# A change to a kernel

A Trainium2 kernel in Tile for eight cores. Each change is traced through the code before it is run; then its result is given, and at the end why.

## The inputs

From the reference program:

~~~python
kernel_name = 'mk_macaron_d1_jaxref_r4_3e321f'
_drawn_inputs = setup_float32
def setup_float32(seed: int=0):
    np.random.seed(seed)
    _w = jnp.asarray
    def _L0_attn_setup():
        import jax, jax.numpy as jnp
        import numpy as np
        D_MODEL = 256
        N_HEADS = 16
        K_TOP = 64
        D_HEAD = D_MODEL // N_HEADS
        key = jax.random.key(0)
        ks = jax.random.split(key, 9)
        B, L = (8, 1024)
        bound = 1.0 / np.sqrt(D_MODEL)
        lin = lambda k: jax.random.uniform(k, (D_MODEL, D_MODEL), jnp.float32, -bound, bound)
        vec = lambda k: jax.random.uniform(k, (D_MODEL,), jnp.float32, -bound, bound)
        return {'query': jax.random.normal(ks[0], (B, L, D_MODEL), jnp.float32), 'Wq': lin(ks[1]), 'bq': vec(ks[2]), 'Wk': lin(ks[3]), 'bk': vec(ks[4]), 'Wv': lin(ks[5]), 'bv': vec(ks[6]), 'Wo': lin(ks[7]), 'bo': vec(ks[8])}
    _L0_attn_in = _L0_attn_setup()
    def _L0_ffn_setup():
        import jax, jax.numpy as jnp
        import numpy as np
        B, S, H, E = (2, 2048, 256, 8)
        SCALE = 0.5
        key = jax.random.key(0)
        k1, k2 = jax.random.split(key)
        x = jax.random.normal(k1, (B, S, H), dtype=jnp.float32)
        gate_w = jax.random.normal(k2, (E, H), dtype=jnp.float32) * 0.02
        coeff = SCALE * (1.0 + 0.05 * jnp.arange(E, dtype=jnp.float32))
        expert_w = coeff[:, None, None] * jnp.eye(H, dtype=jnp.float32)
        return {'x': x, 'gate_w': gate_w, 'expert_w': expert_w}
    _L0_ffn_in = _L0_ffn_setup()
    _d = {'L0_attn_query': _L0_attn_in['query'], 'L0_attn_Wq': _L0_attn_in['Wq'], 'L0_attn_bq': _L0_attn_in['bq'], 'L0_attn_Wk': _L0_attn_in['Wk'], 'L0_attn_bk': _L0_attn_in['bk'], 'L0_attn_Wv': _L0_attn_in['Wv'], 'L0_attn_bv': _L0_attn_in['bv'], 'L0_attn_Wo': _L0_attn_in['Wo'], 'L0_attn_bo': _L0_attn_in['bo'], 'L0_ffn_gate_w': _L0_ffn_in['gate_w'], 'L0_ffn_expert_w': _L0_ffn_in['expert_w']}
    _x0 = _d['L0_attn_query']
    _d['L0_attn_query'] = jax.random.normal(jax.random.fold_in(jax.random.key(0), 1), (16, 1024, 256), dtype=_x0.dtype)
    del _x0
    return _d
def setup_float32(seed=0):
    import zlib
    import numpy as np
    out = dict(_drawn_inputs(seed))
    spreads = {}
    factors = {'L0_attn_Wq': 5.775,
     'L0_attn_bq': 7.62,
     'L0_attn_Wk': 8.0,
     'L0_attn_bk': 8.0,
     'L0_attn_Wv': 8.0,
     'L0_attn_bv': 7.388,
     'L0_attn_Wo': 4.629,
     'L0_attn_bo': 2.874}
    for name, (base, spread) in spreads.items():
        noise = np.random.default_rng([zlib.crc32(name.encode()), seed]).standard_normal(out[name].shape)
        drawn = base * np.exp(spread * noise) if base else spread * noise
        out[name] = jnp.asarray(drawn.astype(out[name].dtype))
    for name, factor in factors.items():
        out[name] = (out[name] * factor).astype(out[name].dtype)
    return out
def setup_inputs():
    return {k: jnp.asarray(v).astype(jnp.bfloat16) for k, v in setup_float32(0).items()}
~~~

## The kernel

This version passes the check below. Lines that stand in the diff are not repeated here, as marked.

~~~python
import numpy as np
import concourse.bass as bass
import concourse.tile as tile
from concourse import mybir
from concourse.libnrt import (
    PhysicalAddress,
    get_dma_mask_from_physical,
    logical_to_physical_core_id,
)
F32 = mybir.dt.float32
F16 = mybir.dt.float16
BF16 = mybir.dt.bfloat16
ALU = mybir.AluOpType
ACTF = mybir.ActivationFunctionType
AX = mybir.AxisListType
P = 128
L = 1024
D = 256
E = 8
NS = 8
NF = 258
TOPK = 64
QS = 1.0 / 256.0
BIG = 1.0e30
LO_IDX = [0, 1, 4, 5, 8, 9, 12, 13, 16]
def input_shard_spec():
    return {"L0_attn_query": (("core_a", "core_b", "hbm"), None, None)}
def _tokens():
    p = np.arange(P)
    tok = np.zeros((NS, P), np.int64)
    for j in range(4):
        tok[j] = 4 * p + j
        tok[4 + j] = 512 + 4 * p + j
    return tok
def _constants():
    tok = _tokens()
    two_pi = 2.0 * np.pi / L
    fe = np.full(NF, -1, np.int64)
    fo = np.full(NF, -1, np.int64)
    fe[:257] = 2 * np.arange(257)
    fo[:256] = 2 * np.arange(256) + 1
    allf = np.arange(513)
    fw = np.zeros((P, 17, NF))
    for j in range(4):
        n = tok[j].copy()
        ang_e = two_pi * np.outer(n, np.where(fe < 0, 0, fe))
        ang_o = two_pi * np.outer(n, np.where(fo < 0, 0, fo))
        ce = np.cos(ang_e) * (fe >= 0)
        co = np.cos(ang_o) * (fo >= 0)
        se = -np.sin(ang_e) * (fe >= 0)
        so = -np.sin(ang_o) * (fo >= 0)
        ang = two_pi * np.outer(n, allf)
        co[:, 256] = np.cos(ang).sum(1) / 513.0
        so[:, 256] = -np.sin(ang).sum(1) / 513.0
        if j == 0:
            ce[0] = (fe >= 0) * 1.0
            co[0] = 0.0
            co[0, 256] = 514.0 / 2 / 513.0
            se[0] = 0.0
            so[0] = 0.0
        fw[:, j * 4 + 0] = ce
        fw[:, j * 4 + 1] = co
        fw[:, j * 4 + 2] = se
        fw[:, j * 4 + 3] = so
    fw[0, 16, :256] = 1.0
    fw[0, 16, 256] = 512.0 / 2 / 513.0
    iv = np.zeros((P, 8, NS * P))
    tt = tok.reshape(-1)
    for c in range(8):
        g = c % 4
        f = 2 * (128 * (g % 2) + np.arange(P)) + (1 if g >= 2 else 0)
        ang = two_pi * np.outer(f, tt)
        if c < 4:
            w = np.where(f == 0, 1.0, 2.0)[:, None]
            iv[:, c] = w * np.cos(ang)
        else:
            m = -2.0 * np.sin(ang)
            if g == 0:
                m[0] = np.where(tt % 2 == 0, 1.0, -1.0)
            iv[:, c] = m
    fwl = fw[:, LO_IDX] - fw[:, LO_IDX].astype(np.float16).astype(np.float64)
    gs = np.zeros((P, 2, 2, 64))
    ex = np.zeros((P, 2, 2, P))
    for m in range(2):
        for par in range(2):
            for c in range(P):
                r = par * 32 + 8 * m + c // 16
                gs[c, m, par, r] = 1.0
                ex[r, m, par, c] = 1.0
    ident = np.eye(P)
    flip = ident[::-1]
# ... lines 92 to 99 stand in the diff
        sw[r, 64 + (r + 32) % 64] = 1.0
    return small.astype(np.float16), iv.reshape(P, -1).astype(np.float16), sw.astype(np.float32)
def kernel(tc: tile.TileContext, ins: dict, outs: list) -> None:
    nc = tc.nc
    x = ins["L0_attn_query"]
    out = outs[0]
    small_np, iv_np, sw_np = _constants()
    small_d = nc.inline_tensor(small_np, name="c_small")
    iv_d = nc.inline_tensor(iv_np, name="c_iv")
    sw_d = nc.inline_tensor(sw_np, name="c_sw")
    NSM = small_np.shape[1]
    from contextlib import ExitStack
    with ExitStack() as es:
        ec = es.enter_context
        cp = ec(tc.tile_pool(name="consts", bufs=1))
        dp = ec(tc.tile_pool(name="dram", bufs=2, space=bass.MemoryType.DRAM))
        wk = ec(tc.tile_pool(name="work", bufs=2))
        w1 = ec(tc.tile_pool(name="work1", bufs=1))
        sm = ec(tc.tile_pool(name="small", bufs=3))
        pT = ec(tc.tile_pool(name="pT", bufs=1, space=bass.MemoryType.PSUM))
        pF = ec(tc.tile_pool(name="pF", bufs=2, space=bass.MemoryType.PSUM))
# ... lines 121 to 191 stand in the diff
        gc = cp.tile([E, D], F32, name="gc")
        nc.vector.tensor_scalar(gc[:], gw[:], gmean[:], None, ALU.add)
        gh = cp.tile([E, 2, D], BF16, name="gh")
        nc.vector.tensor_copy(gh[:, 0, :], gc[:])
        nc.vector.tensor_tensor(gh[:, 1, :], gc[:], gh[:, 0, :], ALU.subtract)
        gt = cp.tile([P, 2, 2, E], BF16, name="gt")
        ptg = pT.tile([P, 2, 2, E], BF16, tag="pt")
        for k in range(2):
# ... lines 200 to 226 stand in the diff
            mv = sm.tile([P, 4, 2], F32, tag="bnmv")
            for s in range(4):
# ... lines 229 to 243 stand in the diff
                        nc.tensor.transpose(pt[:, k, s * P:(s + 1) * P], src[:, hh * 4 + s, k * P:(k + 1) * P], idt)
                nc.scalar.copy(xT[:, :, hh * 512:(hh + 1) * 512], pt[:])
                mv, rs = stats(src, hh)
                hr = sm.tile([P, 4], F32, tag="hr")
                hs = sm.tile([P, 4], F32, tag="hs")
                hb = sm.tile([P, 4], F32, tag="hb")
                nc.vector.tensor_scalar_mul(hr[:], rs[:], 0.5)
                nc.vector.tensor_scalar(hs[:], rs[:], 0.5, 1.0, ALU.mult, ALU.add)
                nc.vector.scalar_tensor_tensor(hb[:], mv[:, :, 0], -0.5, rs[:], ALU.mult, ALU.mult)
# ... lines 253 to 259 stand in the diff
                        for v in range(2):
                            nc.tensor.matmul(ps[:, s, :], lhsT=xT[:, k, o:o + P], rhs=gt[:, k, v, :],
                                             start=(k == 0 and v == 0), stop=(k == 1 and v == 1))
                mx = sm.tile([P, 4, 1], F32, tag="mx")
                oh = sm.tile([P, 4, E], F32, tag="oh")
                oh16 = sm.tile([P, 2, 4, E], F16, tag="oh16")
                nc.vector.tensor_reduce(mx[:], ps[:], axis=AX.X, op=ALU.max)
                nc.vector.tensor_tensor(oh[:], ps[:], mx[:].broadcast_to([P, 4, E]), ALU.is_ge)
                nc.vector.tensor_tensor(oh[:], oh[:], ewt[:].unsqueeze(1).broadcast_to([P, 4, E]), ALU.mult)
                nc.vector.tensor_reduce(mx[:], oh[:], axis=AX.X, op=ALU.max)
                nc.vector.tensor_tensor(oh16[:, 0], oh[:], mx[:].broadcast_to([P, 4, E]), ALU.is_equal)
# ... lines 271 to 303 stand in the diff
                mv, rs = stats(x1, hh)
                nb = sm.tile([P, 4], F32, tag="hb")
                nc.vector.scalar_tensor_tensor(nb[:], mv[:, :, 0], -1.0, rs[:], ALU.mult, ALU.mult)
                for s in range(4):
                    nc.scalar.activation(xn[:, PAIR[hh * 4 + s], :], x1[:, hh * 4 + s, :], ACTF.Identity,
                                         bias=nb[:, s:s + 1], scale=rs[:, s:s + 1])
            x1h = w1.tile([P, 4, D], F16, tag="x1h")
            nc.gpsimd.tensor_copy(x1h[:], x1[:, 4:8, :])
            S32 = w1.tile([P, 4, D], F32, tag="S32")
            S = w1.tile([P, 4, D], F16, tag="S")
            Sl = w1.tile([P, 4, D], F16, tag="Sl")
            Dl = w1.tile([P, 4, D], F16, tag="Dl")
            nc.gpsimd.tensor_tensor(S32[:], xn[:, 0:4, :], xn[:, 4:8, :], ALU.add)
            nc.vector.tensor_tensor(S[:], xn[:, 0:4, :], xn[:, 4:8, :], ALU.add)
            nc.gpsimd.tensor_tensor(Sl[:], S32[:], S[:], ALU.subtract)
            nc.vector.tensor_tensor(Dl[:], xn[:, 0:4, :], xn[:, 4:8, :], ALU.subtract)
            D32 = w1.tile([P, D], F32, tag="D32")
            D0l = w1.tile([P, D], F16, tag="D0l")
            nc.gpsimd.tensor_tensor(D32[:], xn[:, 0, :], xn[:, 4, :], ALU.subtract)
            nc.gpsimd.tensor_tensor(D0l[:], D32[:], Dl[:, 0, :], ALU.subtract)
            FT, FL = [], []
            for m in range(2):
                ft = w1.tile([P, 2, 2, NF], F16, tag=f"ft{m}")
                fl = w1.tile([P, 2, NF], F16, tag=f"fl{m}")
                cs = slice(m * P, (m + 1) * P)
                for ri in range(2):
                    pa = pA.tile([P, 2, 512], F32, tag="pa")
                    for par in range(2):
                        mms = []
                        for j in range(4):
                            a = j * 4 + ri * 2 + par
                            if ri == 1:
                                mms.append((Dl[:, j, cs], fw[:, a, :]))
                            else:
                                mms.append((S[:, j, cs], fw[:, a, :]))
                                mms.append((S[:, j, cs], fwl[:, LO_IDX.index(a), :]))
                                mms.append((Sl[:, j, cs], fw[:, a, :]))
                        if ri == 0 and par == 1:
                            mms.append((Dl[:, 0, cs], fw[:, 16, :]))
                            mms.append((Dl[:, 0, cs], fwl[:, 8, :]))
                            mms.append((D0l[:, cs], fw[:, 16, :]))
                        for i, (l, r) in enumerate(mms):
                            nc.tensor.matmul(pa[:, par, 0:NF], lhsT=l, rhs=r, start=(i == 0), stop=(i == len(mms) - 1))
                    nc.scalar.copy(ft[:, ri], pa[:, :, 0:NF])
                    if ri == 0:
                        nc.vector.tensor_tensor(fl[:], pa[:, :, 0:NF], ft[:, 0], ALU.subtract)
                FT.append(ft)
                FL.append(fl)
            def proj(w, bi, m, ri):
                pa = pA.tile([P, 2, 512], F32, tag="pa")
                for par in range(2):
                    mms = [(wq[w][:, k, m * P:(m + 1) * P], FT[k][:, ri, par, :]) for k in range(2)]
                    if ri == 0 and w != "v":
                        mms += [(wq[w][:, k, m * P:(m + 1) * P], FL[k][:, par, :]) for k in range(2)]
                    for i, (l, r) in enumerate(mms):
                        nc.tensor.matmul(pa[:, par, 0:NF], lhsT=l, rhs=r, start=(i == 0), stop=(i == len(mms) - 1 and ri == 1))
                    if ri == 0:
                        if par == 0:
                            nc.tensor.matmul(pa[:, 0, 0:2], lhsT=brow[:, bi, m * P:(m + 1) * P], rhs=bpat[:, 0, :],
                                             start=False, stop=True)
                        else:
                            nc.tensor.matmul(pa[:, 1, 256:258], lhsT=brow[:, bi, m * P:(m + 1) * P], rhs=bm[:, 0:2],
                                             start=False, stop=True)
                return pa
            pe_ = pS.tile([64, NF], F32, tag="ps")
            Qs, qim = [], []
            mags = []
            for m in range(2):
                pr = proj("q", 0, m, 0)
                qs = w1.tile([P, 2, NF], F32, tag=f"qs{m}")
                nc.scalar.activation(qs[:], pr[:, :, 0:NF], ACTF.Copy, scale=QS)
                Qs.append(qs)
                pi = proj("q", 0, m, 1)
                qi = sm.tile([P, 1], F32, tag="qi")
                nc.vector.tensor_copy(qi[:], pi[:, 1, 256:257])
                qim.append(qi)
# ... lines 380 to 389 stand in the diff
                    nc.tensor.matmul(pe_[:], lhsT=gs[:, m, par, :], rhs=mags[m][:, par, :],
                                     start=(m == 0 and par == 0), stop=(m == 1 and par == 1))
            en = w1.tile([64, NF], F32, tag="en")
            nc.vector.tensor_copy(en[:], pe_[:])
            nc.vector.memset(en[0:64, 257:258], -1.0)
            nc.vector.memset(en[32:64, 256:257], -1.0)
            prods = []
            for m in range(2):
                pk = proj("k", 1, m, 0)
                pd = wk.tile([P, 2, NF], F32, tag="pd")
                nc.vector.tensor_tensor(pd[:], pk[:, :, 0:NF], Qs[m][:], ALU.mult)
                prods.append(pd)
            psc = pS.tile([64, NF], F32, tag="ps")
            for m in range(2):
                for par in range(2):
                    nc.tensor.matmul(psc[:], lhsT=gs32[:, m, par, :], rhs=prods[m][:, par, :],
                                     start=(m == 0 and par == 0), stop=(m == 1 and par == 1))
            sc = w1.tile([64, NF], F32, tag="sc")
            nc.scalar.copy(sc[:], psc[:])
            V = []
            for m in range(2):
                pv = proj("v", 2, m, 0)
                v = w1.tile([P, 2, NF], F16, tag=f"v{m}")
                nc.scalar.copy(v[:], pv[:, :, 0:NF])
                V.append(v)
            vals = sm.tile([64, TOPK], F32, tag="vals")
            cur = en
            for r in range(TOPK // 8):
                nc.vector.max(vals[:, r * 8:r * 8 + 8], cur[:])
                if r < TOPK // 8 - 1:
                    nxt = wk.tile([64, NF], F32, tag="enw")
                    nc.vector.match_replace(nxt[:], vals[:, r * 8:r * 8 + 8], cur[:], -2.0)
                    cur = nxt
            pw = pS.tile([64, TOPK], F32, tag="ps")
            nc.tensor.matmul(pw[:], lhsT=sw[:, 0:64], rhs=vals[:], start=True, stop=True)
            mrg = sm.tile([64, TOPK], F32, tag="mrg")
            thr = sm.tile([64, 1], F32, tag="thr")
            nc.vector.tensor_copy(mrg[:], pw[:])
            mr2 = sm.tile([64, TOPK], F32, tag="mr2")
            nc.vector.tensor_tensor(mr2[:], vals[:], rev(mrg[:]), ALU.max)
            nc.vector.tensor_reduce(thr[:], mr2[:], axis=AX.X, op=ALU.min)
            nm = w1.tile([P, NF], F16, tag="nm")
            at = w1.tile([P, NF], F16, tag="at")
            nc.gpsimd.memset(nm[64:128, :], 0.0)
            nc.gpsimd.memset(at[64:128, :], 0.0)
            pen = w1.tile([64, NF], F32, tag="pen")
            nc.vector.tensor_scalar(pen[:], en[:], thr[:], -BIG, ALU.is_lt, ALU.mult)
            nc.vector.tensor_scalar(nm[0:64, :], en[:], thr[:], None, ALU.is_lt)
            nc.vector.tensor_tensor(pen[:], pen[:], sc[:], ALU.add)
            gm = sm.tile([64, 2], F32, tag="gm")
            nc.vector.tensor_reduce(gm[:, 0:1], pen[:], axis=AX.X, op=ALU.max)
            pg = pS.tile([64, 1], F32, tag="ps")
            nc.tensor.matmul(pg[:], lhsT=sw[:, 0:64], rhs=gm[:, 0:1], start=True, stop=True)
            csc = (1.0 / QS) / (16.0 ** 0.5 + 1e-8)
            nc.vector.tensor_tensor(gm[:, 1:2], gm[:, 0:1], pg[:], ALU.max)
            gb = sm.tile([64, 1], F32, tag="gb")
            nc.vector.tensor_scalar_mul(gb[:], gm[:, 1:2], -csc)
            exv = w1.tile([64, NF], F32, tag="exv")
            sr = sm.tile([64, 1], F32, tag="sr")
            nc.scalar.activation(exv[:], pen[:], ACTF.Exp, bias=gb[:], scale=csc, accum_out=sr[:])
            pz = pS.tile([64, 1], F32, tag="ps")
            nc.tensor.matmul(pz[:], lhsT=sw[:, 64:128], rhs=sr[:], start=True, stop=True)
            zi = sm.tile([64, 1], F32, tag="zi")
            nc.vector.reciprocal(zi[:], pz[:])
            nc.vector.tensor_scalar(at[0:64, :], exv[:], zi[:], None, ALU.mult)
            OF = []
            for m in range(2):
                pat = pA.tile([P, 2, 512], F32, tag="pa")
                for par in range(2):
                    nc.tensor.matmul(pat[:, par, 0:NF], lhsT=ex[:, m, par, :], rhs=at[:], start=True, stop=True)
                t1 = wk.tile([P, 2, NF], F16, tag="t1")
                nc.vector.tensor_tensor(t1[:], pat[:, :, 0:NF], V[m][:], ALU.mult)
                pnm = pA.tile([P, 2, 512], F32, tag="pa")
                for par in range(2):
                    nc.tensor.matmul(pnm[:, par, 0:NF], lhsT=ex[:, m, par, :], rhs=nm[:], start=True, stop=True)
                qr = sm.tile([P, 1], F32, tag="qr")
                nc.vector.tensor_scalar_mul(qr[:], Qs[m][:, 1, 256:257], 1.0 / QS)
                of = w1.tile([P, 2, 2, NF], F16, tag=f"of{m}")
                nc.vector.scalar_tensor_tensor(of[:, 0], pnm[:, :, 0:NF], qr[:], t1[:], ALU.mult, ALU.add)
                nc.scalar.activation(of[:, 1], pnm[:, :, 0:NF], ACTF.Copy, scale=qim[m][:])
                nc.vector.tensor_copy(of[:, 1, 0, 0:1], of[:, 0, 0, 256:257])
                OF.append(of)
            Z = w1.tile([P, 8, D], F16, tag="Z")
            for c2 in range(4):
                pz2 = pF.tile([P, 2, D], F32, tag="py")
                for i in range(2):
                    c = c2 * 2 + i
                    ri, par, hf = c // 4, (c % 4) // 2, c % 2
                    for k in range(2):
                        nc.tensor.matmul(pz2[:, i, :], lhsT=OF[k][:, ri, par, hf * P:(hf + 1) * P], rhs=wq["o"][:, k, :],
                                         start=(k == 0), stop=(k == 1 and c != 0))
                    if c == 0:
                        nc.tensor.matmul(pz2[:, i, :], lhsT=opat[:], rhs=brow[:, 3, :], start=False, stop=True)
                nc.scalar.activation(Z[:, c2 * 2:c2 * 2 + 2, :], pz2[:], ACTF.Copy, scale=1.0 / 1024.0)
            for sp in range(4):
                py = pF.tile([P, 2, D], F32, tag="py")
                for s2 in range(2):
                    s = sp * 2 + s2
                    for c in range(8):
                        nc.tensor.matmul(py[:, s2, :], lhsT=iv[:, c, s * P:(s + 1) * P], rhs=Z[:, c, :],
                                         start=(c == 0), stop=(c == 7 and s < 4))
                    if s >= 4:
                        nc.tensor.matmul(py[:, s2, :], lhsT=(flip0 if s == 4 else flip), rhs=x1h[:, s - 4, :], start=False, stop=True)
                if sp < 2:
                    nc.vector.tensor_tensor(x2[:, sp * 2:sp * 2 + 2, :], py[:], x1[:, sp * 2:sp * 2 + 2, :], ALU.add)
                else:
                    nc.scalar.copy(x2[:, sp * 2:sp * 2 + 2, :], py[:])
        x1s, x2s, x3s = [], [], []
        for b in range(2):
# ... lines 499 to 531 stand in the diff
def gather(tc, nc, x3, rb):
    with tc.collective(replica_groups=[list(range(8))], shared_outs=[rb[:]], sems=1, alternate_barrier_sems=True) as cc:
        (recv,) = cc.sems
        masks = {}
        for arm in tc.SwitchCoreId([mybir.EngineType.Pool], n=128):
            lg = arm.logical
            r = lg % 8
# ... lines 539 to 550 stand in the diff
~~~

## The check

Each version is built for the chip and then run in the instruction-level simulator with its race detector on. The run must end, and the outputs must be finite and agree with the reference within bounds. A version can fail by a data race, a semaphore race, a deadlock, NaN or inf, wrong values, a read of memory that it has not written, or a refusal by the build. The simulator fills memory that was never written with NaN and refuses most reads of bytes that still belong to an earlier tile. Tile gives a tile its slot at its first write; tiles of one tag take their slots in the order in which the code first writes them, while other ready work may be reordered; a deadlock over slots is found when the kernel is built. The race detector takes semaphore waits and drains, with what follows from them, as order. Queue order serves between TensorE's matmuls and transposes, except in the row-tile case below; on another engine it does not order a compute instruction's write after an earlier compute instruction's read, whatever the distance. It also counts as data races, when nothing orders them, two engines on one PSUM bank and 32-partition quadrant, reads included; two matmuls from different row tiles of one tiling mode into one bank and quadrant; and two Pool instructions in which different Q7 cores both read or both write the same 16 partitions, the cores being counted from each operand's start partition. A wait on an engine's compute instruction covers its earlier compute instructions. Most reads of SBUF or PSUM bytes last written under another tensor's name are refused, padding included.

## Change 1, to the kernel above

~~~diff
--- before.py
+++ after.py
@@ -92,8 +92,10 @@
     flip0 = np.zeros((P, P))
     for p in range(P):
         flip0[(P - p) % P, p] = 1.0
-    small = np.concatenate([fw.reshape(P, -1), fwl.reshape(P, -1), gs.reshape(P, -1), ex.reshape(P, -1), flip, flip0, ident], axis=1)
-    sw = np.zeros((64, 128))
+    small = np.concatenate([ident, flip, flip0, gs.reshape(P, -1), ex.reshape(P, -1), fw.reshape(P, -1), fwl.reshape(P, -1)], axis=1)
+    sw = np.zeros((64, 132))
+    for r in range(32):
+        sw[32 + r, 128 + r // 8] = 1.0
     for r in range(64):
         sw[r, (r + 32) % 64] = 1.0
         sw[r, 64 + r] = 1.0
@@ -121,71 +123,77 @@
         pA = ec(tc.tile_pool(name="pA", bufs=2, space=bass.MemoryType.PSUM))
         pS = ec(tc.tile_pool(name="pS", bufs=1, space=bass.MemoryType.PSUM))
         small = cp.tile([P, NSM], F16, name="smallc")
-        NFW = 26 * NF
-        ident = small[:, NSM - P:NSM]
+        C0 = 3 * P
+        C1 = C0 + 256 + 512
+        C2 = C1 + 17 * NF
+        ident = small[:, 0:P]
+        flip = small[:, P:2 * P]
+        flip0 = small[:, 2 * P:C0]
+        gs = small[:, C0:C0 + 256].rearrange("p (m q r) -> p m q r", m=2, q=2)
+        ex = small[:, C0 + 256:C1].rearrange("p (m q r) -> p m q r", m=2, q=2)
+        fw = small[:, C1:C2].rearrange("p (a f) -> p a f", f=NF)
+        fwl = small[:, C2:NSM].rearrange("p (a f) -> p a f", f=NF)
         xin, xraw = [], []
         for b in range(2):
-            t = cp.tile([P, NS, D], BF16, name=f"xin{b}")
-            nc.sync.dma_start(out=t[:, 0:4, :], in_=x[b, 0:512, :].rearrange("(p i) c -> p i c", i=4))
-            tr = cp.tile([P, 4, D], BF16, name=f"xraw{b}")
-            nc.sync.dma_start(out=tr[:], in_=x[b, 512:1024, :].rearrange("(p i) c -> p i c", i=4))
-            xraw.append(tr)
-            if b == 0:
-                nc.scalar.dma_start(out=small[:, NFW:NSM], in_=small_d[:, NFW:NSM])
-            xin.append(t)
+            xin.append(cp.tile([P, NS, D], BF16, name=f"xin{b}"))
+            xraw.append(cp.tile([P, 4, D], BF16, name=f"xraw{b}"))
+        def load_x(b):
+            nc.sync.dma_start(out=xin[b][:, 0:4, :], in_=x[b, 0:512, :].rearrange("(p i) c -> p i c", i=4))
+            nc.scalar.dma_start(out=xraw[b][:], in_=x[b, 512:1024, :].rearrange("(p i) c -> p i c", i=4))
         gw = cp.tile([E, D], BF16, name="gw")
         nc.sync.dma_start(out=gw[:], in_=ins["L0_ffn_gate_w"][:, :])
-        wld = wk.tile([P, E, 2, D], BF16, tag="mk", name="wld")
-        nc.sync.dma_start(out=wld[:], in_=ins["L0_ffn_expert_w"][:, :, :].rearrange("e (t p) h -> p e t h", p=P))
+        nc.scalar.dma_start(out=small[:, 0:C0], in_=small_d[:, 0:C0])
+        load_x(0)
+        wld = w1.tile([P, E, 2, D], BF16, tag="xn", name="wld")
+        sw = cp.tile([64, 132], F32, name="sw")
+        nc.sync.dma_start(out=sw[:], in_=sw_d[:, :])
+        for q in range(2):
+            nc.sync.dma_start(out=wld[:, q * 4:q * 4 + 4], in_=ins["L0_ffn_expert_w"][q * 4:q * 4 + 4, :, :].rearrange("e (t p) h -> p e t h", p=P))
+        load_x(1)
         wq = {}
         for nm in ("q", "k", "v", "o"):
-            t = cp.tile([P, 2, D], BF16, name=f"w{nm}")
-            nc.gpsimd.dma_start(out=t[:], in_=ins[f"L0_attn_W{nm}"][:, :].rearrange("(k p) c -> p k c", p=P))
-            wq[nm] = t
+            wq[nm] = cp.tile([P, 2, D], BF16, name=f"w{nm}")
         brow = cp.tile([P, 4, D], BF16, name="brow")
-        nc.vector.memset(brow[:], 0.0)
-        for i, nm in enumerate(("q", "k", "v", "o")):
-            nc.gpsimd.dma_start(out=brow[0:1, i, :], in_=ins[f"L0_attn_b{nm}"][:].rearrange("(a c) -> a c", a=1))
-        nc.scalar.dma_start(out=small[:, 0:NFW], in_=small_d[:, 0:NFW])
-        sw = cp.tile([64, 128], F32, name="sw")
-        nc.scalar.dma_start(out=sw[:], in_=sw_d[:, :])
         iv = cp.tile([P, 8, NS * P], F16, name="iv")
-        nc.scalar.dma_start(out=iv[:], in_=iv_d[:, :].rearrange("p (c n) -> p c n", c=8))
-        fwa = small[:, 0:NFW].rearrange("p (a f) -> p a f", f=NF)
-        fw = fwa[:, 0:17]
-        fwl = fwa[:, 17:26]
-        o1 = NFW
-        gs = small[:, o1:o1 + 256].rearrange("p (m q r) -> p m q r", m=2, q=2)
-        o1 += 256
-        ex = small[:, o1:o1 + 512].rearrange("p (m q r) -> p m q r", m=2, q=2)
-        o1 += 512
-        flip = small[:, o1:o1 + P]
-        flip0 = small[:, o1 + P:o1 + 2 * P]
+        nc.gpsimd.memset(brow[:], 0.0)
+        def late_loads():
+            nc.sync.dma_start(out=small[:, C1:C2], in_=small_d[:, C1:C2])
+            nc.sync.dma_start(out=small[:, C2:NSM], in_=small_d[:, C2:NSM])
+            for nm in ("q", "k", "v", "o"):
+                nc.sync.dma_start(out=wq[nm][:], in_=ins[f"L0_attn_W{nm}"][:, :].rearrange("(k p) c -> p k c", p=P))
+            for i, nm in enumerate(("q", "k", "v", "o")):
+                nc.sync.dma_start(out=brow[0:1, i, :], in_=ins[f"L0_attn_b{nm}"][:].rearrange("(a c) -> a c", a=1))
+            nc.sync.dma_start(out=small[:, C0:C1], in_=small_d[:, C0:C1])
+            for q in range(2):
+                nc.sync.dma_start(out=iv[:, q * 4:q * 4 + 4], in_=iv_d[:, q * 4096:(q + 1) * 4096].rearrange("p (c n) -> p c n", c=4))
+        epst = cp.tile([P, 4], F32, name="epst")
+        nc.gpsimd.memset(epst[:], -0.5)
+        ewt = cp.tile([P, E], F32, name="ewt")
+        for e in range(E):
+            nc.gpsimd.memset(ewt[:, e:e + 1], float(E - e))
+        sel = cp.tile([P, 72], BF16, name="sel")
+        nc.gpsimd.memset(sel[:], 0.0)
+        nc.gpsimd.memset(sel[:, 39:71].rearrange("p (s e) -> p s e", e=E)[:, :, 0:1], 1.0)
+        ohTs = []
+        for i in range(4):
+            t = cp.tile([P, P], F16, name=f"ohT{i}")
+            nc.gpsimd.memset(t[64:P, :], 0.0)
+            ohTs.append(t)
+        sblk = cp.tile([P, 4, D], F16, name="sblk")
+        nc.gpsimd.memset(sblk[64:P], 0.0)
+        half = cp.tile([P, 2, NF], F32, name="half")
+        nc.gpsimd.memset(half[:], 0.5)
+        bpat = cp.tile([P, 2, 2], BF16, name="bpat")
+        nc.gpsimd.memset(bpat[:], 0.0)
+        nc.gpsimd.memset(bpat[0:1, 0, 0:1], 1024.0)
+        bm = cp.tile([P, 2], F16, name="bm")
+        nc.gpsimd.memset(bm[:], 0.0)
+        nc.gpsimd.memset(bm[0:1, 0:1], 1024.0 / 513.0)
+        opat = cp.tile([P, P], BF16, name="opat")
+        nc.gpsimd.memset(opat[:], 0.0)
+        nc.gpsimd.memset(opat[0:1, 0:1], 1024.0)
         identb = cp.tile([P, P], BF16, name="identb")
         nc.vector.tensor_copy(identb[:], ident)
-        wt = cp.tile([P, 2, E, D], BF16, name="wt")
-        for e in range(E):
-            pt = pT.tile([P, 2, 2, P], BF16, tag="pt")
-            for t in range(2):
-                for k in range(2):
-                    nc.tensor.transpose(pt[:, k, t, :], wld[:, e, t, k * P:(k + 1) * P], identb[:])
-            if e % 2 == 0:
-                nc.scalar.copy(wt[:, :, e, :], pt[:].rearrange("p k t c -> p k (t c)"))
-            else:
-                nc.vector.tensor_copy(wt[:, :, e, :], pt[:].rearrange("p k t c -> p k (t c)"))
-        wsum = cp.tile([P, E, 2], F32, name="wsum")
-        nc.vector.tensor_reduce(wsum[:], wld[:], axis=AX.X, op=ALU.add)
-        wsrc = cp.tile([P, 4, 2, 64], F16, name="wsrc")
-        nc.vector.memset(wsrc[:], 0.0)
-        for s in range(4):
-            nc.vector.tensor_copy(wsrc[:, s, :, 32 + s * E:32 + (s + 1) * E], wsum[:].rearrange("p e t -> p t e"))
-        pws = pT.tile([64, 4, 2, P], F16, tag="pt")
-        for s in range(4):
-            for t in range(2):
-                nc.tensor.transpose(pws[:, s, t, :], wsrc[:, s, t, :], ident)
-        sblk = cp.tile([P, 4, D], F16, name="sblk")
-        nc.vector.memset(sblk[64:P], 0.0)
-        nc.vector.tensor_copy(sblk[0:64], pws[:].rearrange("p s t c -> p s (t c)"))
         gmean = cp.tile([E, 1], F32, name="gmean")
         nc.vector.tensor_reduce(gmean[:], gw[:], axis=AX.X, op=ALU.add)
         nc.vector.tensor_scalar_mul(gmean[:], gmean[:], -1.0 / D)
@@ -200,27 +208,24 @@
             for v in range(2):
                 nc.tensor.transpose(ptg[:, k, v, :], gh[:, v, k * P:(k + 1) * P], identb[0:E, 0:E])
         nc.vector.tensor_copy(gt[:], ptg[:])
-        gs32 = cp.tile([P, 2, 2, 64], F32, name="gs32")
-        nc.gpsimd.tensor_copy(gs32[:], gs)
-        ohTs = []
-        for i in range(4):
-            t = cp.tile([P, P], F16, name=f"ohT{i}")
-            nc.gpsimd.memset(t[64:P, :], 0.0)
-            ohTs.append(t)
-        bpat = cp.tile([P, 2, 2], BF16, name="bpat")
-        nc.vector.memset(bpat[:], 0.0)
-        nc.vector.memset(bpat[0:1, 0, 0:1], 1024.0)
-        bm = cp.tile([P, 2], F16, name="bm")
-        nc.vector.memset(bm[:], 0.0)
-        nc.vector.memset(bm[0:1, 0:1], 1024.0 / 513.0)
-        opat = cp.tile([P, P], BF16, name="opat")
-        nc.vector.memset(opat[:], 0.0)
-        nc.vector.memset(opat[0:1, 0:1], 1024.0)
-        epst = cp.tile([P, 1], F32, name="epst")
-        nc.vector.memset(epst[:], 1e-5)
-        ewt = cp.tile([P, E], F32, name="ewt")
-        for e in range(E):
-            nc.vector.memset(ewt[:, e:e + 1], float(E - e))
+        wt = cp.tile([P, 2, E, D], BF16, name="wt")
+        def prep_w():
+            for e in range(E):
+                pt = pT.tile([P, 2, 2, P], BF16, tag="pt")
+                for t in range(2):
+                    for k in range(2):
+                        nc.tensor.transpose(pt[:, k, t, :], wld[:, e, t, k * P:(k + 1) * P], identb[:])
+                if e % 2 == 0:
+                    nc.scalar.copy(wt[:, :, e, :], pt[:].rearrange("p k t c -> p k (t c)"))
+                else:
+                    nc.vector.tensor_copy(wt[:, :, e, :], pt[:].rearrange("p k t c -> p k (t c)"))
+            pws = pS.tile([64, D], F32, tag="ps")
+            for e in range(E):
+                for k in range(2):
+                    nc.tensor.matmul(pws[:], lhsT=sel[:, 7 - e:71 - e], rhs=wt[:, k, e, :],
+                                     start=(e == 0 and k == 0), stop=(e == E - 1 and k == 1))
+            for s in range(4):
+                nc.vector.tensor_scalar(sblk[0:64, s, :], pws[:], sw[:, 128 + s:129 + s], None, ALU.mult)
         def stats(src, hh):
             sl = slice(hh * 4, hh * 4 + 4)
             st = sm.tile([P, 4, 6], F32, tag="bnst")
@@ -229,15 +234,15 @@
                 nc.vector.bn_stats(st[:, s, :], src[:, hh * 4 + s, :])
                 nc.vector.bn_aggr(mv[:, s, :], st[:, s, :])
             rs = sm.tile([P, 4], F32, tag="rs")
-            nc.scalar.activation(rs[:], mv[:, :, 1], ACTF.Sqrt, bias=epst[:], scale=1.0)
-            nc.vector.reciprocal(rs[:], rs[:])
+            nc.gpsimd.tensor_scalar(rs[:], mv[:, :, 1], 1e-5, None, ALU.add)
+            nc.gpsimd.tensor_tensor(rs[:], rs[:], epst[:], ALU.pow)
             return mv, rs
         PAIR = [0, 1, 2, 3, 4, 7, 6, 5]
         nffn = [0]
-        def ffn(src, idt, tdt, base, dst):
+        def ffn_prep(src, idt, tdt, base):
             xT = wk.tile([P, 2, NS * P], tdt, tag="xT")
+            groups = []
             for hh in range(2):
-                sl = slice(hh * 4, hh * 4 + 4)
                 pt = pT.tile([P, 2, 4 * P], tdt, tag="pt")
                 for k in range(2):
                     for s in range(4):
@@ -253,7 +258,7 @@
                 for s in range(4):
                     nc.scalar.activation(base[:, hh * 4 + s, :], src[:, hh * 4 + s, :], ACTF.Identity,
                                          bias=hb[:, s:s + 1], scale=hs[:, s:s + 1])
-                ps = pS.tile([P, 4, E], F32, tag="ps")
+                ps = pT.tile([P, 4, E], F32, tag="pt")
                 for s in range(4):
                     o = (hh * 4 + s) * P
                     for k in range(2):
@@ -271,33 +276,38 @@
                 nm_ = sm.tile([P, 4, 1], F32, tag="nm_")
                 nc.vector.tensor_scalar_mul(nm_[:], mv[:, :, 0:1], -1.0)
                 nc.vector.tensor_tensor(oh16[:, 1], oh16[:, 0], nm_[:].broadcast_to([P, 4, E]), ALU.mult)
-                po = pS.tile([8 * E, P], F16, tag="ps")
+                po = pT.tile([8 * E, P], F16, tag="pt")
                 nc.tensor.transpose(po[:], oh16[:].rearrange("p v s e -> p (v s e)"), ident)
                 ohT = ohTs[nffn[0] % 4]
                 nffn[0] += 1
                 nc.vector.tensor_copy(ohT[0:64, :], po[:])
                 md = dp.tile([4 * E, P], F16, tag="md")
                 nc.sync.dma_start(out=md[:], in_=ohT[0:4 * E, :])
-                mk = wk.tile([P, 4, E, P], F16, tag="mk")
+                mk = wk.tile([P, 4, E, P], F16, tag="mk", bufs=4)
                 nc.sync.dma_start(out=mk[:].rearrange("p s e n -> p (s e n)"),
                                   in_=md[:].rearrange("r n -> (r n)").partition_broadcast(P))
-                for sp in range(2):
-                    py = pF.tile([P, 2, D], F32, tag="py")
-                    for s2 in range(2):
-                        s = sp * 2 + s2
-                        o = (hh * 4 + s) * P
-                        xm = wk.tile([P, 2, E, P], tdt, tag="xm", bufs=3)
-                        for k in range(2):
-                            nc.vector.tensor_tensor(xm[:, k], xT[:, k, o:o + P].unsqueeze(1).broadcast_to([P, E, P]), mk[:, s], ALU.mult)
-                        nc.tensor.matmul(py[:, s2, :], lhsT=ohT[:], rhs=sblk[:, s, :], start=True, stop=False)
-                        for k in range(2):
-                            for e in range(E):
-                                nc.tensor.matmul(py[:, s2, :], lhsT=xm[:, k, e, :], rhs=wt[:, k, e, :],
-                                                 start=False, stop=(k == 1 and e == E - 1))
-                    for s2 in range(2):
-                        s = sp * 2 + s2
-                        nc.vector.scalar_tensor_tensor(dst[:, hh * 4 + s, :], py[:, s2, :], hr[:, s:s + 1],
-                                                       base[:, hh * 4 + s, :], ALU.mult, ALU.add)
+                groups.append((ohT, mk, hr))
+            return xT, tdt, base, groups
+        def ffn_mm(st, dst, hh):
+            xT, tdt, base, groups = st
+            ohT, mk, hr = groups[hh]
+            for sp in range(2):
+                py = pF.tile([P, 2, D], F32, tag="py")
+                for s2 in range(2):
+                    s = sp * 2 + s2
+                    o = (hh * 4 + s) * P
+                    xm = wk.tile([P, 2, E, P], tdt, tag="xm", bufs=3)
+                    for k in range(2):
+                        nc.vector.tensor_tensor(xm[:, k], xT[:, k, o:o + P].unsqueeze(1).broadcast_to([P, E, P]), mk[:, s], ALU.mult)
+                    nc.tensor.matmul(py[:, s2, :], lhsT=ohT[:], rhs=sblk[:, s, :], start=True, stop=False)
+                    for k in range(2):
+                        for e in range(E):
+                            nc.tensor.matmul(py[:, s2, :], lhsT=xm[:, k, e, :], rhs=wt[:, k, e, :],
+                                             start=False, stop=(k == 1 and e == E - 1))
+                for s2 in range(2):
+                    s = sp * 2 + s2
+                    nc.vector.scalar_tensor_tensor(dst[:, hh * 4 + s, :], py[:, s2, :], hr[:, s:s + 1],
+                                                   base[:, hh * 4 + s, :], ALU.mult, ALU.add)
         def attn(b, x1, x2):
             xn = w1.tile([P, NS, D], F32, tag="xn")
             for hh in range(2):
@@ -380,10 +390,10 @@
                 sqi = wk.tile([P, 2, NF], F32, tag="sqi")
                 nc.scalar.activation(sqi[:], pi[:, :, 0:NF], ACTF.Square, scale=QS)
                 sqr = wk.tile([P, 2, NF], F32, tag="sqr")
-                nc.gpsimd.tensor_tensor(sqr[:], qs[:], qs[:], ALU.mult)
+                nc.scalar.activation(sqr[:], pr[:, :, 0:NF], ACTF.Square, scale=QS)
                 nc.gpsimd.tensor_tensor(sqr[:], sqr[:], sqi[:], ALU.add)
                 mag = wk.tile([P, 2, NF], F16, tag="mag")
-                nc.scalar.activation(mag[:], sqr[:], ACTF.Sqrt, scale=64.0)
+                nc.gpsimd.tensor_tensor(mag[:], sqr[:], half[:], ALU.pow)
                 mags.append(mag)
             for m in range(2):
                 for par in range(2):
@@ -499,33 +509,45 @@
             x1s.append(wk.tile([P, NS, D], F32, tag="x1", name=f"x1_{b}"))
             x2s.append(wk.tile([P, NS, D], F16, tag="x2", name=f"x2_{b}"))
             x3s.append(wk.tile([P, NS, D], BF16, tag="x3", name=f"x3_{b}"))
-        rbs = [nc.dram_tensor(f"rbuf{b}", [8, L, D], BF16) for b in range(2)]
+        rbs = [[nc.dram_tensor(f"rbuf{b}{g}", [8, 512, D], BF16) for g in range(2)] for b in range(2)]
         pid = nc.sync.partition_id()
         is0 = pid == 0
-        def finish(b):
-            gather(tc, nc, x3s[b], rbs[b])
-            for r in range(8):
-                if r == 0:
-                    for g in range(2):
-                        nc.sync.dma_start(out=out[b, g * 512:(g + 1) * 512, :].rearrange("(p i) c -> p i c", i=4),
-                                          in_=x3s[b][:, g * 4:g * 4 + 4, :], cond=is0)
-                else:
-                    nc.sync.dma_start(out=out[2 * r + b, :, :], in_=rbs[b][r, :, :], cond=is0)
-        for b in range(2):
+        def finish(b, g):
+            rb = rbs[b][g]
+            rows = slice(g * 512, (g + 1) * 512)
+            gather(tc, nc, x3s[b][:, g * 4:g * 4 + 4, :], rb)
+            nc.sync.dma_start(out=out[b, rows, :].rearrange("(p i) c -> p i c", i=4), in_=x3s[b][:, g * 4:g * 4 + 4, :], cond=is0)
+            full = out[:, :, :].rearrange("(r b) n c -> b r n c", b=2)
+            nc.sync.dma_start(out=full[b, 1:8, rows, :], in_=rb[1:8, :, :], cond=is0)
+        def flips(b):
             for h in range(2):
                 pf = pF.tile([P, 2, D], F32, tag="py")
                 for i in range(2):
                     s = h * 2 + i
                     nc.tensor.matmul(pf[:, i, :], lhsT=(flip0 if s == 0 else flip), rhs=xraw[b][:, s, :], start=True, stop=True)
                 nc.scalar.copy(xin[b][:, 4 + 2 * h:6 + 2 * h, :], pf[:])
-        ffn(xin[0], identb[:], BF16, x1s[0], x1s[0])
+        flips(0)
+        pa_ = ffn_prep(xin[0], identb[:], BF16, x1s[0])
+        late_loads()
+        gs32 = cp.tile([P, 2, 2, 64], F32, name="gs32")
+        nc.gpsimd.tensor_copy(gs32[:], gs)
+        prep_w()
+        for g in range(2):
+            ffn_mm(pa_, x1s[0], g)
+        flips(1)
+        pb_ = ffn_prep(xin[1], identb[:], BF16, x1s[1])
         attn(0, x1s[0], x2s[0])
-        ffn(xin[1], identb[:], BF16, x1s[1], x1s[1])
-        ffn(x2s[0], ident, F16, x1s[0], x3s[0])
-        finish(0)
+        for g in range(2):
+            ffn_mm(pb_, x1s[1], g)
+        pa_ = ffn_prep(x2s[0], ident, F16, x1s[0])
         attn(1, x1s[1], x2s[1])
-        ffn(x2s[1], ident, F16, x1s[1], x3s[1])
-        finish(1)
+        for g in range(2):
+            ffn_mm(pa_, x3s[0], g)
+            finish(0, g)
+        pb_ = ffn_prep(x2s[1], ident, F16, x1s[1])
+        for g in range(2):
+            ffn_mm(pb_, x3s[1], g)
+            finish(1, g)
 def rev(ap):
     st, n = ap.ap[-1]
     return bass.AP(ap.tensor, ap.offset + st * (n - 1), [list(a) for a in ap.ap[:-1]] + [[-st, n]])
@@ -539,12 +561,10 @@
             phys = [logical_to_physical_core_id(lg - r + q, arm.node_id_4, trn_type="TRN2") for q in range(8)]
             m = [get_dma_mask_from_physical(phys[q], phys[0]) for q in range(8)]
             if r == 0:
-                inc = sum(bin(m[q]).count("1") for q in range(1, 8)) * 2
+                inc = sum(bin(m[q]).count("1") for q in range(1, 8))
                 cc.wait_entry_barrier(synchronizes=[rb[:]])
                 cc.wait_inc(recv, inc, acquire=[rb[:]])
             else:
                 pa = PhysicalAddress.from_phys(phys[0])
-                for g in range(2):
-                    cc.remote_dma(rb[r, g * 512:(g + 1) * 512, :].rearrange("(p i) c -> p (i c)", i=4),
-                                  x3[:, g * 4:g * 4 + 4, :].rearrange("p i c -> p (i c)"), remote_sem=recv,
-                                  pid=pa.pnc, routing_id=pa.rid, dma_engine_mask=m[r])
+                cc.remote_dma(rb[r, :, :].rearrange("(p i) c -> p (i c)", i=4), x3.rearrange("p i c -> p (i c)"),
+                              remote_sem=recv, pid=pa.pnc, routing_id=pa.rid, dma_engine_mask=m[r])
~~~

### Trace

1. The hunks, in order.
- `small` is reordered to ident, flip, flip0, gs, ex, fw, fwl. `sw` grows to 132 columns.
- Loads are redistributed: `wld` moves from tag "mk" to w1 tag "xn", and `late_loads` is added. New constants are `sel`, `half` and a wider `epst`. `wsum` and `wsrc` go.
- `prep_w` forms `pws` by matmul in pS.
- `stats` uses Pool `pow`. `ffn` splits into `ffn_prep` and `ffn_mm`, `ps` and `po` move to pT tag "pt", and "mk" gets `bufs=4`.
- `sqr` comes from ScalarE and `mag` from Pool `pow`.
- Gathers become four, over `rbs[b][g]` of [8, 512, D]. The receive count loses its factor 2.

2. Offsets of `small`. C0 = 384, C1 = 384 + 256 + 512 = 1152, C2 = 1152 + 17·258 = 5538, and NSM = 5538 + 9·258 = 7860. The concatenation has the same order and widths. The four DMAs cover 0:384, 1152:5538, 5538:7860 and 384:1152, so every column is written. `gs32` is copied after `late_loads()` in the code. The first reads of fw, gs and ex are in `attn`, later still. This closes.

3. Does `sel` rebuild the old `sblk`? Its ones are at columns 39, 47, 55 and 63. With `lhsT=sel[:, 7 - e:71 - e]`, row r meets a one when 7 − e + r = 39 + 8s, so r = 32 + 8s + e. For e = 0 the slice is 7:71. For e = 3, s = 1 gives r = 43. For e = 7 the slice is 0:64 and s = 3 gives r = 63. Each row sums `wt[h, k, e, row]` over h and k, which is the old sum over the last axis of `wld`. The mask `sw[32 + r, 128 + r // 8] = 1.0` keeps rows 32 + 8s to 39 + 8s for group s. Rows 64 to 127 come from the memset. The values match the old ones.

4. Could the shared tag "xn" trap the build? `wld` is BF16 [128, 8, 2, 256], 8192 bytes, the same as `xn` in F32. Its last read is the transposes in `prep_w()`. `xn` is first written in `attn(0, ...)`, later in the code, and neither needs the other alive. No cycle.

5. PSUM slots. pT has one slot. In `ffn_prep`, `pt` is read out by `nc.scalar.copy(xT...)`, then `ps` is written and ends its life at the `is_ge`, then `po` is written and copied to `ohT`. The next trip starts `pt` again. Each tile dies before the next first write needs its slot. `pws` in pS is read by four `tensor_scalar` before `pe_`. Banks: pT 1, pF 2, pA 2 × 2, pS 1, total 8. In `attn`, `pr` now lives until the second Square. With `pi` that fills both pA slots, and neither needs a third tile. This closes.

6. Slots kept between `ffn_prep` and `ffn_mm`. `hr` has three slots and two are held. `attn` uses "hb", "rs" and "bnmv" but no "hr". `xT` has two slots with one held. `mk` has four slots with two held. `ohTs` rotates 0,1 / 2,3 / 0,1 / 2,3, each pair consumed before it returns. No deadlock shows.

7. Pool arithmetic. `epst` is [128, 4] of −0.5, the same shape as `rs`. `half` is [128, 2, 258], the same as `sqr`. All are SBUF operands, so the bar on Pool reaching PSUM is respected. ScalarE, not Pool, reads `pr`. The Trainium skill does not say whether Pool accepts `pow`. `mag` loses a factor 8, since the old scale was 64 under a square root. It only feeds a ranking, whose sentinels −1 and −2 stay below zero. Typical |q| near 100 gives about 0.4 in F16, well within range. Values are acceptable.

8. Gathers. A sender now makes one `remote_dma` per collective, and `inc` counts one mask per sender, so the total agrees. Destination row r of [8, 512, D] in "(p i) c" form is 128 × 1024, as is the source slice. The output DMA `full[b, 1:8, rows, :]` takes rows of 2r + b, as before. Four collectives now use `alternate_barrier_sems=True` where two did, and the sender arm shows no wait of its own. Whether a third barrier can meet the signals of the first rests on builder internals not in the code. This stays a possible semaphore fault only.

9. Space. Does `bufs=4` on "mk" fit? One `mk` is 4·8·128·2 = 8192 bytes, so the tag goes from 16384 to 32768. All pools are open together under one ExitStack, so the tags add up.
- consts: smallc 15720, xin 8192, xraw 4096, gw 512, wq 4096, brow 2048, iv 16384, sw 528, epst + ewt + sel 192, ohT 1024, sblk 2048, half 2064, bpat + bm 12, opat + identb 512, gmean + gc + gh + gt 2116, wt 8192, gs32 1024. Sum 68760.
- work: xT 8192, mk 32768, xm 12288, sqi + sqr + pd 12384, mag + enw + t1 6192, x1 16384, x2 8192, x3 8192. Sum 104592.
- work1: xn 8192, x1h 2048, S32 4096, S + Sl + Dl 6144, D32 + D0l 1536, ft 4128, fl 2064, qs 4128, en + sc + pen + exv 4128, v 2064, nm + at 1032, of 4128, Z 4096. Sum 47784.
- small: about 1.5 KB in three slots, near 4.6 KB.

10. The total is 68760 + 104592 + 47784 = 221136, plus about 4600, near 225700 bytes per partition. The Trainium skill's SBUF page gives 224 KiB active, less 16 KiB for DMA-descriptor scratch, so 208 KiB or 212992 bytes usable. The three big pools alone exceed that by 8144 bytes, before the small pool.

11. Does the same sum admit the passing kernel? Undoing the change removes 16384 for mk, 2064 for half, 144 for sel, 16 for sw and 12 for epst, and adds 1024 for `wsrc` and 64 for `wsum`. That gives about 208200, under 212992. So the accounting is consistent with the earlier version and the excess comes from `bufs=4`. Moving `wld` to "xn" saves nothing against it, since "mk" was already sized at 8192. If the scratch were not reserved, the limit would be 229376 and the kernel would fit by some 3.6 KB. No printed line removes the reservation.

12. Weighing. The offsets, the `sel` matmul, the PSUM slots and the receive counts close. The barrier reuse is only possible and could matter only at run time. The SBUF total is met first, at allocation, and does not depend on the schedule. The forecast is that the build refuses the kernel for lack of SBUF space, with the size of the scratch reservation as the main doubt.

Verdict before the run: the build refuses it (chance of passing: 30 in 100).

### Result

The version was refused by the build.

~~~text
ValueError: Not enough space for pool "work1" with 47 kb per partition, max_allocated=0 in MemoryType.SB. There was 38.15625 kb per partition left
Pool allocated at kernel.py:139
~~~

## Trying a fix

Steps 9 to 11 found this: `bufs=4` on "mk" adds 16384 bytes. "work1" needs 47 kb, step 9's 47784 bytes with padding, but 38.15625 kb is left. Three slots leave 46.15625 kb, still short. Two suffice, because only one `ffn_prep` state awaits `ffn_mm`.

~~~diff
--- before.py
+++ after.py
@@ -284,5 +284,5 @@
                 md = dp.tile([4 * E, P], F16, tag="md")
                 nc.sync.dma_start(out=md[:], in_=ohT[0:4 * E, :])
-                mk = wk.tile([P, 4, E, P], F16, tag="mk", bufs=4)
+                mk = wk.tile([P, 4, E, P], F16, tag="mk")
                 nc.sync.dma_start(out=mk[:].rearrange("p s e n -> p (s e n)"),
                                   in_=md[:].rearrange("r n -> (r n)").partition_broadcast(P))
~~~

Two slots return 16 kb, so 54.15625 kb stands before "work1" and about 7.15 kb after it; the small pool needs about 4.6 kb. Each `ffn_prep` writes two "mk" tiles, and both calls of `ffn_mm` read them before the next `ffn_prep` in the code, so no slot cycle arises. The space total is sound. The remaining risks were hidden until now: `pow` on Pool, and four collectives on alternating barrier semaphores. Chance of passing: 66 in 100.

The patched version passed the check.

The run confirms that two "mk" slots free enough space and that the order of tiles forms no slot cycle; the patched version was not run on a chip. It cures the fault for the check, because the pools really take less. Given up are the two extra "mk" slots: a later `ffn_prep` must wait for the earlier group's reads before it refills one. `pow` on Pool and the four gathers passed in the simulator only.

## Why change 1 failed

Every pool is open together under one ExitStack, so every tag, multiplied by its slots and with each tile rounded up to 32 bytes, must fit the partition. The Trainium skill's SBUF page leaves about 208 KiB, 212992 bytes, after the DMA scratch. The kernel before the change was protected by `mk` at two slots. With two again, the added `half` fits as well, and 2624 bytes remain after `small`.

On a chip. The build refuses this version, so no program exists and nothing reaches a chip.

The trace in hindsight. Steps 9 to 11 decided it, by the right cause. Step 10's "exceed that by 8144 bytes" is an undercount. Rounding each tile up to 32 bytes adds 168 bytes in `consts`, 240 in `work` and 344 in `work1`, and 160 more bytes are taken that the printed tiles do not account for, so the shortfall is 9056, 912 more. The unrounded sums of the three big pools in step 9 recount correctly; `small` is 4704 bytes rounded. Step 11's margin of some 3.6 KB without the reservation is too large for the same reason: it is 2624 bytes. Its figure of about 208200 for the earlier kernel is too low in the same way, by close to 1000 bytes, but still lies under 212992 when corrected. Step 2 is wrong that `gs` is first read in `attn`: the `gs32` copy reads it before, though still after `late_loads()`, so the step's conclusion stands. The doubt about the scratch reservation is settled: the 39072 bytes left fit 208 KiB, not 224. Step 7's doubt whether Pool takes `pow` is settled for the build and simulator, since the patched version keeps it. Step 8's possible barrier reuse is not touched by the repair; the patched version has the same gathers and met no fault there.

To carry over. When a change adds buffers to a large tag or adds constant tiles, add up every pool open at once, each tile rounded up to 32 bytes and multiplied by its slots, against 208 KiB per partition. Count how many tiles of the tag are held at once before giving it more slots.
